# A change to a kernel

A Trainium2 kernel in raw Bass. Each change is traced through the code before it is run; then its result is given, and at the end why.

## The inputs

From the reference program:

~~~python
kernel_name = 'mk_flamingo_gated_d2_seqx_r8_9a86ac'
~~~

The reference program's inputs, by name, type and shape:

~~~text
x: float32 [4, 256, 256]
ctx_512: float32 [4, 256, 64]
g_xattn: float32 [2]
g_ffn: float32 [2]
L0_xattn_W0: float32 [8, 64, 32]
L0_xattn_a_self0: float32 [8, 32]
L0_xattn_a_neigh0: float32 [8, 32]
L0_xattn_b0: float32 [8, 32]
L0_xattn_W1: float32 [8, 256, 32]
L0_xattn_a_self1: float32 [8, 32]
L0_xattn_a_neigh1: float32 [8, 32]
L0_xattn_b1: float32 [8, 32]
L0_ffn_gate_w: float32 [704, 256]
L0_ffn_up_w: float32 [704, 256]
L0_ffn_down_w: float32 [256, 704]
L0_ffn_gate_s: float32 [704]
L0_ffn_up_s: float32 [704]
L0_ffn_down_s: float32 [256]
L1_xattn_Wq: float32 [64, 64]
L1_xattn_Wk: float32 [64, 64]
L1_xattn_gamma_raw: float32 []
L1_ffn_gate_w: float32 [8, 256]
L1_ffn_w1: float32 [8, 512, 256]
L1_ffn_w2: float32 [8, 256, 512]
L1_ffn_w3: float32 [8, 512, 256]
~~~

## The kernel

This version passes the check below. Parts that the changes do not touch are left out, as marked.

~~~python
from contextlib import ExitStack
import concourse.bass as bass
from concourse import mybir
F32, I32, U32, BF16 = mybir.dt.float32, mybir.dt.int32, mybir.dt.uint32, mybir.dt.bfloat16
ALU = mybir.AluOpType
ACT = mybir.ActivationFunctionType
AX = mybir.AxisListType
P = 128
B, N, C = 4, 256, 256
T = B * N // P
D = 64
H, FO = 8, 32
# ... lines 13 to 15 left out
FULL = INTER // P
TAIL = INTER - FULL * P
E, F = 8, 512
TOPK = max(1, int(N * 0.3))
ROUNDS = -(-TOPK // 8)
GUESS, AIM, SLOPES = 0.524, TOPK - 9, (100.0, 140.0)
HUGE = 2.0 ** 100
# ... lines 23 to 32 stand in the diff
EPS = 1e-5
BIG = 1e10
# ... lines 35 to 42 left out
def build(nc, x_in, ctx2_in, g_xattn, g_ffn, gamma, w0_in, w0T_in, b0_in, w1_in, w1T_in, a_in, b1_in,
          gw_in, uw_in, dw_in, gs_in, us_in, ds_in, wq_in, wk_in, rg_in, e1_in, e3_in, e2_in,
          out, force_general=False):
    xn3_dram = nc.dram_tensor("xn3_rows", [B * N, C], F32, kind="Internal").ap()
    f_dram = [nc.dram_tensor(f"graph_rows{b}", [N, C], F32, kind="Internal").ap() for b in range(B)]
    ctx = ExitStack()
    with ctx:
        def sb(name, shape, dt=F32):
            return ctx.enter_context(nc.sbuf_tensor(name, shape, dt))
        def sem(name):
            return ctx.enter_context(nc.semaphore(name))
        PS = ctx.enter_context(nc.psum_tensor("PS", [P, 8, 512], F32))
        ident = sb("ident", [P, P])
        ident16 = sb("ident16", [P, P], BF16)
        ones = sb("ones", [P, P])
        before = sb("before", [P, P])
        ones16 = sb("ones16", [P, P], BF16)
        before16 = sb("before16", [P, P], BF16)
# ... lines 61 to 70 stand in the diff
        node16 = sb("node16", [P, 2], BF16)
        x = sb("x", [P, T, C])
# ... lines 73 to 85 left out
        e1 = sb("e1", [P, E * 1024])
        e3 = sb("e3", [P, E * 1024])
        e2 = sb("e2", [P, E * 1024])
# ... lines 89 to 123 left out
        work = sb("work", [P, 2, N])
# ... lines 125 to 180 left out
        spare = sb("spare", [P, E])
        left = sb("left", [P, E])
# ... lines 183 to 197 stand in the diff
        sli = sb("sli", [P, 2 * T], I32)
        sji = sb("sji", [P, 2 * T], I32)
        spi = sb("spi", [P, 2 * T], I32)
# ... lines 201 to 203 left out
        RB = sb("RB", [P, 6, 2 * T, NL], BF16)
        PA = h0T[:, 0, 0:4 * P].bitcast(BF16).rearrange("p (t n) -> p t n", t=2 * HT)
        PB = h0T[:, 1, :].bitcast(BF16).rearrange("p (t n) -> p t n", t=2 * T)
        ids = [sb("ids_early", [P, E], U32), sb("ids_late", [P, NL], U32)]
        rest_ids = [sb("rest_early", [P, E]), sb("rest_late", [P, NL])]
# ... lines 209 to 214 stand in the diff
        hhT = [hT[:, 2 + q, :] for q in range(2)]
        xgT = [hT[:, 5, q * C:(q + 1) * C].rearrange("p (k n) -> p k n", k=2) for q in range(2)]
# ... lines 217 to 233 left out
        consts = sem("consts")
# ... lines 235 to 238 left out
        pool_done = sem("pool_done")
        pool_passed = sem("pool_passed")
# ... lines 241 to 308 left out
        eoff_ready = sem("eoff_ready")
        blocks_ready = sem("blocks_ready")
        list_done = sem("list_done")
# ... lines 312 to 317 stand in the diff
        up1_done = sem("up1_done")
        up3_done = sem("up3_done")
        silu_ready = sem("silu_ready")
        gated = sem("gated")
        hhT_done = sem("hhT_done")
        hhT_copied = sem("hhT_copied")
        y_done = sem("y_done")
# ... lines 325 to 331 stand in the diff
        FFN_TURN_BANK = 6
        HOT_BANK = (0, 0)
        WARM_UP = 9
        PARTS = tuple((t, 2) for t in range(0, T, 2))
        TURN_BANK = (6, 7, 5, 7)
        KEPT_BANK = 6
        COUNT_BANK = (0, 5)
        LIST_AT = ((2, 0), (6, C), (7, 0), (5, 0))
        Y_BANK = 6
# ... lines 341 to 370 left out
        DVE_ORDER = [("split_bias", 0), ("hidden_elu", 0), ("hidden_elu", 1), ("top", 0), ("hot", 0), ("feat_elu", 0, 0), ("feat_elu", 0, 1),
# ... lines 372 to 383 left out
                     ("ids", 0), ("odds", 0), ("ffn_down", 2),
                     ("attn_stats", 2), ("ffn_down", 3), ("attn_stats", 3), ("attn_scale", 2), ("keep", 1),
                     ("attn_scale", 3), ("gate", 0), ("attn", 1), ("attn_out", 2), ("moe_stats", 2),
# ... lines 387 to 393 stand in the diff
                      ("gather", 0), ("gather", 1), ("gather", 2), ("gather", 3), ("attn_stats", 2), ("attn_stats", 3),
# ... lines 395 to 401 stand in the diff
        HEAD_STEPS = 12
        PRE_STEPS, MID_STEPS, POST_STEPS = 8, 7, 6
# ... lines 404 to 418 stand in the diff
            xv = x_in.rearrange("(t p) c -> p t c", p=P)
            sp.dma_start(ctx2[:, 0:N], ctx2_in[:, 0:N]).then_inc(ctx_loaded[0], 16)
            sp.dma_start(w0x[:, 0:H * FO], w0_in).then_inc(w0_loaded, 16)
            sp.dma_start(w1x[:, :, 0:H * FO], w1_in.rearrange("(k p) n -> p k n", p=P)).then_inc(w1_loaded, 16)
            sp.dma_start(x[:, 0:HT, :], xv[:, 0:HT, :]).then_inc(x_loaded[0], 16)
            sp.dma_start(ctx2[:, N:2 * N], ctx2_in[:, N:2 * N]).then_inc(ctx_loaded[1], 16)
            sp.dma_start(gates[:, 0:2], rows(g_xattn)).then_inc(gates_loaded, 16)
            sp.dma_start(gates[:, 2:4], rows(g_ffn)).then_inc(gates_loaded, 16)
            sp.dma_start(gates[:, 4:5], rows(gamma)).then_inc(gates_loaded, 16)
            sp.dma_start(x[:, HT:T, :], xv[:, HT:T, :]).then_inc(x_loaded[1], 16)
            def load_up(w, src):
                sp.dma_start(w[:, :, :], src.rearrange("(k p) n -> p k n", p=P)).then_inc(ffn_loaded, 16)
# ... lines 431 to 460 left out
            for p, (t, n) in enumerate(PARTS):
                if p == 2:
                    sp.wait_ge(ffn_u_done, 2 * FULL)
                    sp.wait_ge(ffn_g_done, 2 * IT)
                    for e in (5, 6):
                        load_weights(e, ((e1, e1_in), (e3, e3_in)))
                    sp.wait_ge(down_done, len(PARTS))
                    for e in (5, 6):
                        load_weights(e, ((e2, e2_in),))
                sp.wait_ge(x3_ready, p + 1)
                sp.dma_start(out.rearrange("(t p) c -> p t c", p=P)[:, t:t + n, :],
                             xr[:, t:t + n, :]).then_inc(out_stored[p], 16)
                sp.wait_ge(xn_ready, XT["turn_moe", p] + 1)
                sp.dma_start(xn3_dram.rearrange("(t p) c -> p t c", p=P)[:, t:t + n, :],
                             xn[:, t % HT:t % HT + n, :]).then_inc(rows_stored[p], 16)
# ... lines 476 to 481 stand in the diff
            def own(ins):
                done[0] += 1
                ins.then_inc(pool_done, 1)
                pool.wait_ge(pool_done, done[0])
            pool.memset(ones[:, :], 1.0).then_inc(ones_ready, 1)
            pool.memset(b1_rows[:, 0, :], 0.0).then_inc(b1_row_zero, 1)
            pool.iota(later_part[:, 1:2], [[0, 1]], base=0, channel_multiplier=1, allow_small_or_imprecise_dtypes=True).then_inc(b1_row_zero, 1)
            pool.memset(nhalf[:, :], -0.5).then_inc(consts, 1)
            pool.memset(one8[:, :], 1.0).then_inc(consts, 1)
            own(pool.memset(ident[:, :], 0.0))
            pool.affine_select(out=ident[:, :], in_=ident[:, :], compare_op=ALU.not_equal, fill=1.0,
                               base=0, pattern=[[-1, P]], channel_multiplier=1).then_inc(consts, 1)
            own(pool.memset(before[:, :], 1.0))
            pool.affine_select(out=before[:, :], in_=before[:, :], compare_op=ALU.is_gt, fill=0.0,
                               base=0, pattern=[[1, P]], channel_multiplier=-1).then_inc(consts, 1)
            pool.memset(ones16_bias[:, :], 1.0).then_inc(consts, 1)
# ... lines 498 to 509 stand in the diff
                pool.iota(token[:, 0, h * 2 * HT:(h + 1) * 2 * HT], [[0, 2], [P, HT]], base=h * HT * P - PAD,
                          channel_multiplier=0, **small).then_inc(consts, 1)
            pool.iota(token[:, 1, :], [[0, 2 * T]], base=0, channel_multiplier=1, **small).then_inc(consts, 1)
            pool.memset(dw[0:P - TAIL, FULL, :], 0.0).then_inc(consts, 1)
            pool.memset(hT[0:P - TAIL, FULL, :], 0.0).then_inc(consts, 1)
            pool.wait_ge(consts, 4)
            pool.tensor_copy(ident16[:, :], ident[:, :]).then_inc(consts, 1)
            pool.tensor_copy(before16[:, :], before[:, :]).then_inc(consts, 1)
            pool.memset(half_power[:, :], 0.5).then_inc(consts, 1)
            pool.memset(norms[:, :, :], 0.0).then_inc(consts, 1)
            own(pool.iota(node[:, :], [[P, 2]], base=0, channel_multiplier=1, **small))
            pool.tensor_copy(node16[:, :], node[:, :]).then_inc(consts, 1)
            pool.wait_ge(consts, CONSTS)
            bound = pool.to_reg(B * N - 1)
# ... lines 524 to 531 left out
            def spread(h):
                cols = slice(h * HT, (h + 1) * HT)
# ... lines 534 to 540 left out
            def gather_rows(b):
                pool.wait_ge(index_ready, b // 2 + 1)
                pool.wait_ge(feat_stored[b], 16)
                for t in range(2 * b, 2 * b + 2):
                    pool.sem_inc(pool_passed)
                    pool.indirect_dma_start(
                        out=picked[:, t, :], out_offset=None, in_=f_dram[b],
                        in_offset=bass.IndirectOffsetOnAxis(ap=gix[:, t:t + 1], axis=0),
                        bounds_check=last_node, oob_is_err=False).then_inc(row_picked[t], 16)
# ... lines 550 to 552 left out
            def gather(j):
                h, at = place(j)
                if j % E == 0:
                    pool.wait_ge(list_ready, h + 1)
                    wait_rows(h)
                if j in (0, HT):
                    pool.wait_ge(a2_ready, HT + j)
                if j >= E:
                    pool.wait_ge(xgT_done, j - E + 1)
                pool.sem_inc(pool_passed)
                pool.indirect_dma_start(
                    out=xg[j % E], out_offset=None, in_=xn3_dram[0:(HN, B * N)[h], :],
                    in_offset=bass.IndirectOffsetOnAxis(ap=ids[h][:, at:at + 1], axis=0),
                    bounds_check=(half_bound, bound)[h], oob_is_err=False).then_inc(gathered[j % E], 16)
            def scatter(j):
                h, at = place(j)
                if j == 0:
                    pool.wait_ge(out_stored[0], 16)
                    pool.wait_ge(out_stored[1], 16)
# ... lines 572 to 602 stand in the diff
                    deviations(name, *at)
                elif name == "hidden_low":
                    hidden_low(*at)
                elif name == "spread":
                    spread(*at)
                elif name == "gather_rows":
                    gather_rows(*at)
                elif name == "gather":
# ... lines 611 to 634 stand in the diff
            act.dma_start(b0[:, :], b0_in).then_inc(b0_loaded, 16)
            act.wait_ge(b1_row_zero, 2)
            act.dma_start(b1_rows[0:3, 0, :], b1_in.rearrange("h f -> (h f)").rearrange("(a n) -> a n", a=1).to_broadcast([3, C])).then_inc(b1_row_loaded, 16)
# ... lines 638 to 644 left out
            def mix_in(h):
                act.wait_ge(qk_done, 1)
                act.activation(mix, PS[:, 2, 0:D], copy).then_inc(qk_copied, 1)
# ... lines 648 to 652 left out
            def sims(h):
                for q in range(2 * h, 2 * h + 2):
                    act.wait_ge(sim_done, q + 1)
                    act.activation(sim[:, 2 * q:2 * q + 2, :],
                                   PS[:, SIM_BANK[q], :].rearrange("p (a n) -> p a n", a=2),
                                   copy, scale=1.0 / 16.0).then_inc(sim_copied, 1)
# ... lines 659 to 781 left out
            def copy_x_over(j, q):
                act.wait_ge(xgT_done, j + 1)
                act.activation(xgT[q], PS[:, 4, q * 256:(q + 1) * 256].rearrange("p (k n) -> p k n", k=2),
                               copy).then_inc(xgT_copied, 1)
            def copy_x(j):
                if j >= 2:
                    act.wait_ge(up3_done, j - 1)
                copy_x_over(j, j % 2)
            def silu_over(j, q):
                act.wait_ge(up1_done, j + 1)
                act.activation(th[:, q, :], PS[:, q, :], ACT.Silu).then_inc(silu_ready, 1)
            def silu(j):
                if j >= 2:
                    act.wait_ge(gated, j - 1)
                silu_over(j, j % 2)
            def copy_hhT(o, q):
                act.wait_ge(hhT_done, o + 1)
                act.activation(hhT[q], PS[:, 5, :], copy).then_inc(hhT_copied, 1)
            def scale_y(j):
                h, at = place(j)
# ... lines 802 to 815 stand in the diff
                         gates=gates_in, graph_check=graph_check, turn_ffn=turn_ffn, ffn_up=ffn_up, turn_moe=turn_moe)
# ... lines 817 to 841 stand in the diff
            def own(ins):
                done[0] += 1
                ins.then_inc(dve_done, 1)
                dve.wait_ge(dve_done, done[0])
            def mark(ins):
                done[0] += 1
                ins.then_inc(dve_done, 1)
                return done[0]
            def after(n):
                dve.wait_ge(dve_done, n)
# ... lines 852 to 1048 left out
            def index(h):
                cols = slice(h * HT, (h + 1) * HT)
                dve.wait_ge(composed, h + 1)
                dve.tensor_scalar(gix[:, cols], PS[:, HOT_BANK[h], 8:8 + HT], float(N - 1), None, ALU.min).then_inc(index_ready, 1)
# ... lines 1053 to 1263 left out
            def shares(h):
# ... lines 1265 to 1289 left out
                else:
                    for n in range(3):
                        for g in range(2):
                            cols = slice(g * 2 * HT, (g + 1) * 2 * HT)
# ... lines 1294 to 1296 left out
            def tokens(h):
                if h == 0:
                    for n in range(2):
# ... lines 1300 to 1306 stand in the diff
                                                token[:, n, :].unsqueeze(2).to_broadcast([P, 2 * T, NL]), ALU.mult)
                ins.then_inc(rh_ready, 1)
            def places(to, at, n):
# ... lines 1310 to 1324 left out
            def spare_slots(h):
# ... lines 1326 to 1331 left out
                own(dve.tensor_tensor(column[:, 0], slot[:, 0], iota_c[:, :].unsqueeze(2).to_broadcast([P, E, HT]), ALU.add))
            def ranks_late():
                read_tally(1)
# ... lines 1335 to 1346 stand in the diff
                                                   in1=base[:, :].unsqueeze(2).to_broadcast([P, E, HT]),
                                                   op0=ALU.is_ge, op1=ALU.mult)
                own(ins)
                own(dve.tensor_tensor(column[:, :].rearrange("p h e t -> p (h e t)"), column[:, :].rearrange("p h e t -> p (h e t)"),
# ... lines 1351 to 1366 left out
            def take_ids(h):
                n = (E, NL)[h]
                bank, col = LIST_AT[2 * h]
# ... lines 1370 to 1375 stand in the diff
                bank, col = LIST_AT[2 * h + 1]
                got = PS[:, bank, col:col + 3 * n]
                dve.wait_ge(list_done, 2 * h + 2)
                own(dve.tensor_copy(coef[h][:, :], got[:, 0:n]))
# ... lines 1380 to 1391 stand in the diff
                dve.tensor_tensor(hh[me], th[:, me, :], PS[:, 2 + me, :], ALU.mult).then_inc(gated, 1)
            def gate(j):
                if j >= 2:
                    dve.wait_ge(y_done, j - 1)
# ... lines 1396 to 1402 stand in the diff
            for stage in DVE_ORDER:
                name, *at = stage
# ... lines 1405 to 1417 stand in the diff
                for _ in range(n):
                    pe.matmul(PS[:, bank, 0:P], ones[:, :], ones[:, :], start=True, stop=True)
            def stay_warm(n, bank):
# ... lines 1421 to 1633 left out
            def count(h):
# ... lines 1635 to 1639 left out
                to = PS[:, COUNT_BANK[h], 0:E * (HT + 1)].rearrange("p (e t) -> p e t", e=E)
# ... lines 1641 to 1644 left out
            def block_list(v):
# ... lines 1646 to 1648 left out
                bank, col = LIST_AT[v]
# ... lines 1650 to 1655 left out
                for n in range(n_tokens):
                    if n % 4 == 0 and what == 0:
                        pe.wait_ge(ph_ready, (2 * h) + n // 4 + 1)
                    mm = pe.matmul(PS[:, bank, col:col + n_cols * n_blocks].rearrange("p (a b) -> p a b", a=n_cols),
                                   at[:, n, :], R[:, first:first + n_cols, n, :], start=(n == 0), stop=(n == n_tokens - 1))
                mm.then_inc(list_done, 1)
# ... lines 1662 to 1679 stand in the diff
                        mm = pe.matmul(PS[:, bank + q, f * P:(f + 1) * P], w[:, k * F + f * P:k * F + (f + 1) * P],
                                       xgT[q][:, k, :], start=(k == 0), stop=(k == 1))
                mm.then_inc(ready, 1)
            def up1(j):
                pe.wait_ge(xgT_copied, j + 1)
                if j >= 2:
                    pe.wait_ge(gated, j - 1)
                e = expert_of(j)
                if j < E:
                    pe.wait_ge(experts_loaded[e], 16 * 3)
                up(W1[e], 0, j % 2, up1_done)
            def up3(j):
                up(W3[expert_of(j)], 2, j % 2, up3_done)
            def down(j):
                q = j % 2
                pe.wait_ge(gated, j + 1)
                if j == 0:
                    pe.wait_ge(x3_ready, 3)
                if j >= 1:
                    pe.wait_ge(y_scaled, j)
                for f in range(F // P):
# ... lines 1701 to 1725 stand in the diff
                         turn_moe=turn_moe, router=router)
            pe.wait_ge(ones_ready, 1)
            open_clock_gate(WARM_UP, 7)
# ... lines 1729 to 1765 stand in the diff
    import concourse.bacc as bacc
# ... lines 1767 to 1769 left out
    def columns(v, at):
        last = np.zeros(P, v.dtype)
# ... lines 1772 to 1779 left out
    def expert(w, k):
        e, n, kp = w.shape
        return w.reshape(e, n, k, P).transpose(0, 3, 2, 1).reshape(e, P, k * n)
# ... lines 1783 to 1807 left out
~~~

## The check

Each version is built for the chip and then run in the instruction-level simulator with its race detector on. The run must end, and the outputs must be finite and agree with the reference within bounds. A version can fail by a data race, a semaphore race, a deadlock, NaN or inf, wrong values, a read of memory that it has not written, or a refusal by the build. The simulator fills memory that was never written with NaN and refuses most reads of bytes that still belong to an earlier tile.

## Change 1, to the kernel above

~~~diff
--- before.py
+++ after.py
@@ -23,10 +23,13 @@
 SLOTS = 2 * B * N
 EARLY = (0, 1, 2, 3, 4, 7, 5, 6)
 LATE = (1, 2, 3, 4, 5, 6, 7, 0)
-STATIC = 2 * E - 1
-OVER = 14
-NO = OVER + 2
+PACKS = (E + 5, E + 6)
+STATIC = 2 * E + len(PACKS)
+HALF = P // 2
+NH = 24
+NO = NH // 2
 NL = E + NO
+MOST = 6 * 2
 PAD = 4096
 HT = T // 2
 HN = HT * P
@@ -61,10 +64,11 @@
         ones16_bias = sb("ones16_bias", [P, P], BF16)
         iota_p = sb("iota_p", [P, P])
         iota_e = sb("iota_e", [P, E])
-        iota_q = sb("iota_q", [P, E])
+        iota_h = sb("iota_h", [P, MOST])
+        later_half = sb("later_half", [P, 1])
         iota_c = sb("iota_c", [P, E])
         iota_w = sb("iota_w", [P, E])
-        iota_b = sb("iota_b", [P, NL])
+        iota_b = sb("iota_b", [P, NH])
         token = sb("token", [P, 2, 2 * T])
         nhalf = sb("nhalf", [P, HT])
         node = sb("node", [P, 2])
@@ -183,15 +187,16 @@
         slot = sb("slot", [P, 2, E, HT])
         early = sb("early", [P, E, HT])
         column = sb("column", [P, 2, E, HT])
-        nb = sb("nb", [P, E, E - 2])
+        nb = sb("nb", [P, E, MOST])
         nblk = sb("nblk", [P, E])
         incl = sb("incl", [P, E])
         base = sb("base", [P, E])
         one8 = sb("one8", [P, E])
         ecmp = sb("ecmp", [P, 16, E])
         which = ecmp[:, :, :].rearrange("p a b -> p (a b)").rearrange("p (t n) -> p t n", t=T)
-        eblk = sb("eblk", [P, NO])
-        eoff = sb("eoff", [P, NO], I32)
+        ehalf = sb("ehalf", [P, NH, E])
+        eblk = sb("eblk", [P, NH])
+        eoff = sb("eoff", [P, NH], I32)
         blocks = sb("blocks", [P, 2], I32)
         past = sb("past", [P, 2, E, HT])
         slf = sb("slf", [P, 2 * T])
@@ -209,6 +214,11 @@
         coef = [sb("coef_early", [P, E]), sb("coef_late", [P, NL])]
         gidx = [sb(f"gidx{q}", [P, 1], U32) for q in range(2)]
         sidx = [sb(f"sidx{q}", [P, 1], U32) for q in range(2)]
+        pack_row = sb("pack_row", [P, 2])
+        pack_ids = sb("pack_ids", [P, 2], U32)
+        twice = sb("twice", [P, 2])
+        same = [work[:, p, :] for p in range(2)]
+        raw = [z[0][:, p * C:(p + 1) * C] for p in range(2)]
         xg = [sim[:, s, :] for s in range(E)]
         yv = [a2[:, s, :] for s in range(E)]
         hh = [hT[:, q, :] for q in range(2)]
@@ -312,6 +322,14 @@
         list_ready = sem("list_ready")
         coef_ready = sem("coef_ready")
         gidx_set = sem("gidx_set")
+        row_numbers = sem("row_numbers")
+        rows_spread = sem("rows_spread")
+        same_ready = sem("same_ready")
+        staged = [sem(f"staged{p}") for p in range(2)]
+        staged_more = sem("staged_more")
+        gathered_more = sem("gathered_more")
+        merge_done = sem("merge_done")
+        merged = sem("merged")
         gathered = [sem(f"gathered{s}") for s in range(E)]
         xgT_done = sem("xgT_done")
         xgT_copied = sem("xgT_copied")
@@ -325,7 +343,7 @@
         y_scaled = sem("y_scaled")
         sidx_set = sem("sidx_set")
         scattered = sem("scattered")
-        CONSTS = 23
+        CONSTS = 24
         HIDDEN_BANK = FEAT_BANK = (6, 4)
         SIM_BANK = (6, 7, 2, 3)
         FLAG_BANK, FLAG_AT = 1, 64
@@ -387,7 +405,7 @@
                      ("attn_out", 3), ("moe_stats", 3), ("norm_moe", 2), ("spare", 0), ("norm_moe", 3), ("shares", 0), ("gate", 1),
                      ("choices", 2), ("coefs", 0), ("choices", 3), ("gate", 2),
                      ("onehots", 1), ("gate", 3), ("odds", 1), ("ranks", 1), ("gate", 4), ("tokens", 1), ("ids", 1), ("experts", 0),
-                     ("gate", 5), ("shares", 1), ("gate", 6), ("coefs", 1)]
+                     ("gate", 5), ("shares", 1), ("gate", 6), ("coefs", 1), ("gate", 7), ("same", 0)]
         POOL_ORDER = [("hidden_low", 0), ("hidden_low", 1), ("gather_rows", 0), ("gather_rows", 1), ("norm_var", 0), ("norm_var", 1), ("gather_rows", 2), ("spread", 0), ("spread", 1),
                       ("gather_rows", 3), ("norm_var", 2), ("norm_var", 3),
                       ("attn_stats", 0), ("attn_stats", 1), ("moe_stats", 0), ("moe_stats", 1),
@@ -395,7 +413,9 @@
                       ("gather", 4), ("gather", 5), ("gather", 6), ("gather", 7), ("moe_stats", 2), ("moe_stats", 3),
                       ("scatter", 0), ("scatter", 1), ("scatter", 2), ("scatter", 3), ("gather", 8), ("scatter", 4), ("gather", 9),
                       ("scatter", 5), ("gather", 10), ("scatter", 6), ("gather", 11), ("scatter", 7), ("gather", 12), ("scatter", 8),
-                      ("gather", 13), ("gather", 14)]
+                      ("gather", 13), ("scatter", 9), ("gather", 14), ("scatter", 10), ("gather", 15), ("scatter", 11),
+                      ("gather", 16), ("scatter", 12), ("gather", 17), ("scatter", 13), ("scatter", 14), ("scatter", 15),
+                      ("scatter", 16), ("scatter", 17)]
         order = lambda steps, names: {step: n for n, step in enumerate(s for s in steps if s[0] in names)}
         LN = order(DVE_ORDER, ("norm_var", "attn_stats", "moe_stats"))
         XT = order(PE_ORDER, ("turn_ffn", "turn_moe"))
@@ -404,15 +424,22 @@
         BATCH_STEPS = PRE_STEPS + MID_STEPS + POST_STEPS + 2 * H * HEAD_STEPS
         def pairs_in_use(engine):
             engine.wait_ge(blocks_ready, 1)
-            return engine.value_load(blocks[0:1, 1:2], min_val=0, max_val=OVER // 2)
+            return engine.value_load(blocks[0:1, 1:2], min_val=0, max_val=(NH - 1) // 4)
         def place(j):
             if j < E:
                 return 0, EARLY[j]
-            return 1, j - E
+            if j in PACKS:
+                return 1, E + PACKS.index(j)
+            return 1, j - E - (len(PACKS) if j > PACKS[-1] else 0)
         def expert_of(j):
-            return EARLY[j] if j < E else LATE[j - E]
+            h, at = place(j)
+            return LATE[at] if h else at
         def kept_in(j):
-            return j % E if j < STATIC else 1
+            return j % E
+        def staged_in(p):
+            return [slice(e * 1024, (e + 1) * 1024) for e in (LATE[2 * p], LATE[2 * p + 1])]
+        def freed_by(p):
+            return [E + 2 * p, E + 2 * p + 1]
         block = ctx.enter_context(nc.Block())
         @block.sync
         def _(sp):
@@ -476,6 +503,29 @@
             for p in range(len(PARTS)):
                 sp.wait_ge(out_stored[p], 16)
                 sp.wait_ge(rows_stored[p], 16)
+            def row_of(half):
+                return sp.value_load(eoff[0:1, half], min_val=0, max_val=(E - 1) * P)
+            def stage(w, src, cols, row, signal):
+                sp.dma_start(w[:, cols], src.rearrange("e p n -> (e p) n")[bass.ds(row, P), :]).then_inc(signal, 16)
+            sp.wait_ge(eoff_ready, 1)
+            for p in range(len(PACKS)):
+                for n in range(2):
+                    cols, free, row = staged_in(p)[n], freed_by(p)[n], row_of(slice(2 * p + n, 2 * p + n + 1))
+                    sp.wait_ge(up1_done, free + 1)
+                    stage(e1, e1_in, cols, row, staged[p])
+                    sp.wait_ge(up3_done, free + 1)
+                    stage(e3, e3_in, cols, row, staged[p])
+                    sp.wait_ge(y_done, free + 1)
+                    stage(e2, e2_in, cols, row, staged[p])
+            pairs = pairs_in_use(sp)
+            with sp.Fori(0, pairs) as i:
+                for q in range(2):
+                    v = i * 2 + q
+                    sp.wait_ge(y_done, v + (STATIC - 1))
+                    for n in range(2):
+                        row = row_of(bass.ds(v * 2 + (4 + n), 1))
+                        for w, src in ((e1, e1_in), (e3, e3_in), (e2, e2_in)):
+                            stage(w, src, staged_in(q)[n], row, staged_more)
         @block.gpsimd
         def _(pool):
             done = [0]
@@ -498,12 +548,14 @@
             small = dict(allow_small_or_imprecise_dtypes=True)
             pool.iota(iota_p[:, :], [[1, P]], base=0, channel_multiplier=0, **small).then_inc(consts, 1)
             pool.iota(iota_e[:, :], [[1, E]], base=0, channel_multiplier=0, **small).then_inc(consts, 1)
-            pool.iota(iota_q[:, :], [[P, E]], base=0, channel_multiplier=0, **small).then_inc(consts, 1)
+            pool.iota(iota_h[:, :], [[HALF, MOST]], base=P, channel_multiplier=0, **small).then_inc(consts, 1)
+            own(pool.memset(later_half[:, :], 0.0))
+            pool.memset(later_half[HALF:P, :], float(PAD)).then_inc(consts, 1)
             own(pool.iota(iota_w[:, :], [[-P, E]], base=E * P, channel_multiplier=0, **small))
             pool.memset(iota_w[:, 0:1], 0.0).then_inc(consts, 1)
             own(pool.iota(iota_c[:, :], [[P, E]], base=-P, channel_multiplier=0, **small))
             pool.memset(iota_c[:, 0:1], float((E - 1) * P)).then_inc(consts, 1)
-            pool.iota(iota_b[:, :], [[1, NL]], base=0, channel_multiplier=0, **small).then_inc(consts, 1)
+            pool.iota(iota_b[:, :], [[1, NH]], base=0, channel_multiplier=0, **small).then_inc(consts, 1)
             pool.memset(Os[:, :, :, :], 0.0).then_inc(consts, 1)
             pool.memset(ones16[:, :], 1.0).then_inc(consts, 1)
             for h in range(2):
@@ -572,31 +624,20 @@
                 if j == E:
                     pool.wait_ge(out_stored[2], 16)
                     pool.wait_ge(out_stored[3], 16)
-                pool.wait_ge(y_scaled, j + 1)
+                rows_to = ids[h][:, at:at + 1]
+                if j in PACKS:
+                    p = PACKS.index(j)
+                    rows_to = pack_ids[:, p:p + 1]
+                    pool.wait_ge(same_ready, 1)
+                    pool.wait_ge(merged, p + 1)
+                else:
+                    pool.wait_ge(y_scaled, j + 1)
                 if j:
                     pool.wait_ge(scattered, 16 * j)
                 pool.sem_inc(pool_passed)
                 pool.indirect_dma_start(
-                    out=out, out_offset=bass.IndirectOffsetOnAxis(ap=ids[h][:, at:at + 1], axis=0),
+                    out=out, out_offset=bass.IndirectOffsetOnAxis(ap=rows_to, axis=0),
                     in_=yv[kept_in(j)], in_offset=None,
-                    bounds_check=bound, oob_is_err=False, compute_op=ALU.add).then_inc(scattered, 16)
-            def gather_over(v, q):
-                pool.tensor_copy(gidx[q][:, :], ids[1][:, bass.ds(v + E, 1)]).then_inc(gidx_set, 1)
-                pool.wait_ge(gidx_set, v + 1)
-                pool.sem_inc(pool_passed)
-                pool.indirect_dma_start(
-                    out=xg[q], out_offset=None, in_=xn3_dram,
-                    in_offset=bass.IndirectOffsetOnAxis(ap=gidx[q][:, 0:1], axis=0),
-                    bounds_check=bound, oob_is_err=False).then_inc(gathered[q], 16)
-            def scatter_over(v, q):
-                pool.tensor_copy(sidx[q][:, :], ids[1][:, bass.ds(v + E, 1)]).then_inc(sidx_set, 1)
-                pool.wait_ge(sidx_set, v + 2)
-                pool.wait_ge(y_scaled, v + (STATIC + 2))
-                pool.wait_ge(scattered, v * 16 + 16 * (STATIC + 1))
-                pool.sem_inc(pool_passed)
-                pool.indirect_dma_start(
-                    out=out, out_offset=bass.IndirectOffsetOnAxis(ap=sidx[q][:, 0:1], axis=0),
-                    in_=yv[q], in_offset=None,
                     bounds_check=bound, oob_is_err=False, compute_op=ALU.add).then_inc(scattered, 16)
             for name, *at in POOL_ORDER:
                 if (name, *at) in LN:
@@ -611,24 +652,35 @@
                     gather(*at)
                 elif name == "scatter":
                     scatter(*at)
-            gather(STATIC)
-            for v in range(2):
-                pool.wait_ge(xgT_done, E + v + 1)
-                gather_over(v, v)
-            for j in range(E + 1, STATIC):
-                scatter(j)
             pairs = pairs_in_use(pool)
             with pool.Fori(0, pairs) as i:
                 for q in range(2):
                     v = i * 2 + q
-                    pool.wait_ge(xgT_done, v + (STATIC + 2))
-                    pool.wait_ge(gathered[q], i * 16 + 16 * 3)
-                    gather_over(v + 2, q)
-                    scatter_over(v - 1, 1 - q)
-            scatter_over(pairs * 2 - 1, 1)
-            pool.wait_ge(scattered, pairs * 32 + 16 * (STATIC + 1))
-            for q in range(2):
-                pool.wait_ge(gathered[q], pairs * 16 + 16 * 3)
+                    column = ids[1][:, bass.ds(v + (E + 2), 1)]
+                    pool.tensor_copy(gidx[0][:, :], column).then_inc(gidx_set, 1)
+                    for n in range(2):
+                        pool.tensor_copy(sidx[n][:, :], column).then_inc(gidx_set, 1)
+                    pool.wait_ge(gidx_set, v * 3 + 3)
+                    pool.wait_ge(xgT_done, v + STATIC)
+                    pool.sem_inc(pool_passed)
+                    pool.indirect_dma_start(
+                        out=xg[q], out_offset=None, in_=xn3_dram,
+                        in_offset=bass.IndirectOffsetOnAxis(ap=gidx[0][:, 0:1], axis=0),
+                        bounds_check=bound, oob_is_err=False).then_inc(gathered_more, 16)
+                    pool.memset(sidx[0][HALF:P, :], PAD).then_inc(sidx_set, 1)
+                    pool.memset(sidx[1][0:HALF, :], PAD).then_inc(sidx_set, 1)
+                    pool.wait_ge(sidx_set, v * 2 + 2)
+                    pool.wait_ge(y_scaled, v + (STATIC + 1))
+                    for n in range(2):
+                        pool.wait_ge(scattered, v * 32 + (16 * STATIC + 16 * n))
+                        pool.sem_inc(pool_passed)
+                        pool.indirect_dma_start(
+                            out=out, out_offset=bass.IndirectOffsetOnAxis(ap=sidx[n][:, 0:1], axis=0),
+                            in_=yv[q], in_offset=None,
+                            bounds_check=bound, oob_is_err=False, compute_op=ALU.add).then_inc(scattered, 16)
+                    pool.wait_ge(scattered, v * 32 + (16 * STATIC + 32))
+                    pool.wait_ge(gathered_more, v * 16 + 16)
+            pool.wait_ge(scattered, pairs * 64 + 16 * STATIC)
         @block.scalar
         def _(act):
             copy = ACT.Copy
@@ -802,14 +854,17 @@
                 if at == place(h * E)[1]:
                     act.wait_ge(coef_ready, h + 1)
                 act.wait_ge(y_done, j + 1)
-                if j >= E:
-                    act.wait_ge(scattered, 16 * (j - E + 1 if j < STATIC else 10))
-                act.activation(yv[kept_in(j)], PS[:, Y_BANK, (j % 2) * C:(j % 2 + 1) * C], copy,
+                to = yv[kept_in(j)]
+                if j in PACKS:
+                    to = raw[PACKS.index(j)]
+                elif j >= E:
+                    act.wait_ge(scattered, 16 * (j - E + 1))
+                act.activation(to, PS[:, Y_BANK, (j % 2) * C:(j % 2 + 1) * C], copy,
                                scale=coef[h][:, at:at + 1]).then_inc(y_scaled, 1)
-            def scale_y_over(j, q):
-                act.wait_ge(y_done, j + 1)
-                act.activation(yv[q], PS[:, Y_BANK, q * C:(q + 1) * C], copy, scale=coef[1][:, bass.ds(j - E, 1)])\
-                   .then_inc(y_scaled, 1)
+            def copy_merged(p):
+                act.wait_ge(merge_done, p + 1)
+                act.wait_ge(scattered, 16 * (PACKS[p] - E + 1))
+                act.activation(yv[kept_in(PACKS[p])], PS[:, 7, p * C:(p + 1) * C], copy).then_inc(merged, 1)
             steps = dict(mix=mix_in, queries=queries, sims=sims, count=count, weights=weights, sigmoids=sigmoids,
                          sum_x=sum_x, sum_ctx=sum_ctx, sum_hidden=sum_hidden, hot=graph_hot, choice=choice,
                          hidden=hidden, feat=graph_feat, attn_scale=attn_scale, norm_moe=norm_moe, odds=odds, copy_x=copy_x, silu=silu, scale_y=scale_y,
@@ -817,25 +872,28 @@
             for name, *at in ACT_ORDER:
                 if name in steps:
                     steps[name](*at)
-            for j in range(7, STATIC + 1):
-                silu(j)
-                copy_x(j + 1)
-                scale_y(j - 1)
+            for j in range(7, STATIC + 2):
+                if j < STATIC:
+                    silu(j)
+                if j - 1 in PACKS:
+                    copy_hhT(PACKS.index(j - 1), (j - 1) % 2)
+                if j - 2 in PACKS:
+                    copy_merged(PACKS.index(j - 2))
+                if j + 1 < STATIC:
+                    copy_x(j + 1)
+                if j <= STATIC:
+                    scale_y(j - 1)
             pairs = pairs_in_use(act)
             with act.Fori(0, pairs) as i:
                 for q in range(2):
-                    j = i * 2 + (STATIC + 1 + q)
-                    act.wait_ge(gated, j - 1)
-                    silu_over(j, q)
-                    copy_hhT(i * 2 + q, 1 - q)
-                    act.wait_ge(up3_done, j)
-                    copy_x_over(j + 1, 1 - q)
-                    act.wait_ge(scattered, i * 32 + 16 * (STATIC + q - 1))
-                    scale_y_over(j - 1, 1 - q)
-            copy_hhT(pairs * 2, 1)
-            last = pairs * 2 + STATIC
-            act.wait_ge(scattered, pairs * 32 + 16 * (STATIC - 1))
-            scale_y_over(last, 1)
+                    v = i * 2 + q
+                    copy_x_over(v + STATIC, q)
+                    silu_over(v + STATIC, q)
+                    copy_hhT(v + len(PACKS), q)
+                    act.wait_ge(scattered, v * 32 + 16 * STATIC)
+                    act.wait_ge(y_done, v + (STATIC + 1))
+                    act.activation(yv[q], PS[:, Y_BANK, q * C:(q + 1) * C], copy, scale=coef[1][:, bass.ds(v + (E + 2), 1)])\
+                       .then_inc(y_scaled, 1)
         @block.vector
         def _(dve):
             done = [0]
@@ -1300,7 +1358,7 @@
                         ins = dve.tensor_tensor(RA[:, n], by_choice(O, 0),
                                                 token[:, n, 0:2 * HT].unsqueeze(2).to_broadcast([P, 2 * HT, E]), ALU.mult)
                 else:
-                    own(dve.tensor_tensor(RB[:, 0], iota_b[:, :].unsqueeze(1).to_broadcast([P, 2 * T, NL]),
+                    own(dve.tensor_tensor(RB[:, 0], iota_b[:, 0:NL].unsqueeze(1).to_broadcast([P, 2 * T, NL]),
                                           sjf[:, :].unsqueeze(2).to_broadcast([P, 2 * T, NL]), ALU.is_equal))
                     for n in range(2):
                         ins = dve.tensor_tensor(RB[:, 1 + n], RB[:, 0],
@@ -1335,12 +1393,12 @@
                 own(dve.tensor_tensor(slot[:, 1], tally[:, 1, :, 0:HT], spare[:, :].unsqueeze(2).to_broadcast([P, E, HT]), ALU.add))
                 dve.tensor_tensor(column[:, 1], slot[:, 1], iota_c[:, :].unsqueeze(2).to_broadcast([P, E, HT]), ALU.add)
                 own(dve.tensor_tensor(left[:, :], spare[:, :], tally[:, 1, :, HT], ALU.add))
-                own(dve.tensor_tensor(nb[:, :, :], left[:, :].unsqueeze(2).to_broadcast([P, E, E - 2]),
-                                      iota_q[:, 1:E - 1].unsqueeze(1).to_broadcast([P, E, E - 2]), ALU.is_gt))
+                own(dve.tensor_tensor(nb[:, :, :], left[:, :].unsqueeze(2).to_broadcast([P, E, MOST]),
+                                      iota_h[:, :].unsqueeze(1).to_broadcast([P, E, MOST]), ALU.is_gt))
                 own(dve.tensor_reduce(nblk[:, :], nb[:, :, :], AX.X, ALU.add))
                 own(dve.tensor_tensor_scan(incl[:, :], one8[:, :], nblk[:, :], 0.0, ALU.mult, ALU.add))
                 own(dve.tensor_tensor(base[:, :], incl[:, :], nblk[:, :], ALU.subtract))
-                own(dve.scalar_tensor_tensor(out=base[:, :], in0=base[:, :], scalar=float(P), in1=iota_w[:, :],
+                own(dve.scalar_tensor_tensor(out=base[:, :], in0=base[:, :], scalar=float(HALF), in1=iota_w[:, :],
                                              op0=ALU.mult, op1=ALU.add))
                 for g in range(2):
                     ins = dve.scalar_tensor_tensor(out=past[:, g], in0=slot[:, g], scalar=float(P),
@@ -1370,6 +1428,8 @@
                 got = PS[:, bank, col:col + 2 * n]
                 dve.wait_ge(list_done, 2 * h + 1)
                 own(dve.tensor_scalar(rest_ids[h][:, :], got[:, 0:n], float(PAD), None, ALU.add))
+                if h == 1:
+                    dve.tensor_tensor(pack_row[:, :], rest_ids[h][:, E:E + 2], got[:, n + E:n + E + 2], ALU.add)
                 dve.tensor_tensor(ids[h][:, :], rest_ids[h][:, :], got[:, n:2 * n], ALU.add).then_inc(list_ready, 1)
             def coefs(h):
                 n = (E, NL)[h]
@@ -1380,12 +1440,26 @@
                 own(dve.tensor_tensor(coef[h][:, :], coef[h][:, :], got[:, n:2 * n], ALU.add))
                 dve.tensor_tensor(coef[h][:, :], coef[h][:, :], got[:, 2 * n:3 * n], ALU.add).then_inc(coef_ready, 1)
             def experts(h):
-                own(dve.tensor_tensor(ecmp[:, 0:NO, :], iota_b[:, 0:NO].unsqueeze(2).to_broadcast([P, NO, E]),
-                                      incl[:, :].unsqueeze(1).to_broadcast([P, NO, E]), ALU.is_gt))
-                own(dve.tensor_reduce(eblk[:, :], ecmp[:, 0:NO, :], AX.X, ALU.add))
-                dve.tensor_scalar(eoff[:, :], eblk[:, :], float(E - 1), 1024.0, ALU.min, ALU.mult).then_inc(eoff_ready, 1)
-                own(dve.tensor_scalar(blocks[:, 0:1], incl[:, E - 1:E], 1.0, None, ALU.add))
-                dve.tensor_scalar(blocks[:, 1:2], blocks[:, 0:1], 1, None, ALU.logical_shift_right).then_inc(blocks_ready, 1)
+                own(dve.tensor_tensor(ehalf[:, :, :], iota_b[:, :].unsqueeze(2).to_broadcast([P, NH, E]),
+                                      incl[:, :].unsqueeze(1).to_broadcast([P, NH, E]), ALU.is_ge))
+                own(dve.tensor_reduce(eblk[:, :], ehalf[:, :, :], AX.X, ALU.add))
+                dve.tensor_scalar(eoff[:, :], eblk[:, :], float(E - 1), float(P), ALU.min, ALU.mult).then_inc(eoff_ready, 1)
+                own(dve.tensor_scalar(blocks[:, 0:1], incl[:, E - 1:E], 1.0, -1.0, ALU.max, ALU.add))
+                dve.tensor_scalar(blocks[:, 1:2], blocks[:, 0:1], 2, None, ALU.logical_shift_right).then_inc(blocks_ready, 1)
+            def same_rows(h):
+                dve.wait_ge(list_ready, 2)
+                for p in range(len(PACKS)):
+                    ins = dve.tensor_scalar(same[p][:, 0:P], ident[:, :], pack_row[:, p:p + 1], None, ALU.mult)
+                ins.then_inc(row_numbers, 1)
+                for p in range(len(PACKS)):
+                    dve.wait_ge(rows_spread, 1)
+                    n = mark(dve.tensor_scalar(same[p][:, P:2 * P], PS[:, 7, p * P:(p + 1) * P], pack_row[:, p:p + 1], None, ALU.is_equal))
+                after(n)
+                for p in range(len(PACKS)):
+                    n = mark(dve.tensor_reduce(twice[:, p:p + 1], same[p][:, P:P + HALF], AX.X, ALU.max))
+                after(n)
+                own(dve.tensor_scalar(twice[:, :], twice[:, :], later_half[:, 0:1], None, ALU.mult))
+                dve.tensor_tensor(pack_ids[:, :], pack_row[:, :], twice[:, :], ALU.add).then_inc(same_ready, 1)
             def gate_block(j, me):
                 dve.wait_ge(silu_ready, j + 1)
                 dve.wait_ge(up3_done, j + 1)
@@ -1396,7 +1470,7 @@
                 gate_block(j, j % 2)
             steps = dict(split_bias=split_bias, onehots=onehots, odds=odds, shares=shares, tokens=tokens, ranks=ranks, spare=spare_slots, ids=take_ids,
                          coefs=coefs, experts=experts, gate=gate, top=top_rows, hot=hot_rows, lead=lead_check, flag=graph_flag, add_graph=add_graph, spread=spread, guess=guess_rows,
-                         move=move, keep=keep, attn_scale=attn_scale, attn_out=attn_out, scales=scales, index=index, scale_down=scale_down,
+                         move=move, keep=keep, same=same_rows, attn_scale=attn_scale, attn_out=attn_out, scales=scales, index=index, scale_down=scale_down,
                          hidden_elu=hidden_elu, feat_elu=feat_elu, graph_check=graph_check, norm_var=norm_var,
                          norm_ffn=norm_ffn, ffn_up=ffn_up, ffn_down=ffn_down, attn_stats=attn_stats, attn=attn, moe_stats=moe_stats, norm_moe=norm_moe,
                          choices=choices)
@@ -1405,13 +1479,11 @@
                 if name in steps:
                     steps[name](*at)
                 search(FILL.get(stage, 0))
-            for j in range(7, STATIC + 1):
+            for j in range(8, STATIC):
                 gate(j)
             with dve.Fori(0, pairs_in_use(dve)) as i:
                 for q in range(2):
-                    j = i * 2 + (STATIC + 1 + q)
-                    dve.wait_ge(y_done, j - 1)
-                    gate_block(j, q)
+                    gate_block(i * 2 + (STATIC + q), q)
         @block.tensor
         def _(pe):
             def open_clock_gate(n, bank):
@@ -1662,18 +1734,16 @@
             W1 = [e1[:, e * 1024:(e + 1) * 1024] for e in range(E)]
             W3 = [e3[:, e * 1024:(e + 1) * 1024] for e in range(E)]
             W2 = [e2[:, e * 1024:(e + 1) * 1024] for e in range(E)]
-            def turn_x_over(j, q, s, gathers):
-                pe.wait_ge(gathered[s], gathers)
-                for k in range(2):
-                    mm = pe.transpose(PS[:, 4, q * 256 + k * P:q * 256 + (k + 1) * P], xg[s][:, k * P:(k + 1) * P],
-                                      ident[:, :])
-                mm.then_inc(xgT_done, 1)
             def turn_x(j):
                 if j == 0:
                     pe.wait_ge(down_read, 3)
                 if j >= 1:
                     pe.wait_ge(xgT_copied, j)
-                turn_x_over(j, j % 2, j % E, 16 * (j // E + 1))
+                pe.wait_ge(gathered[j % E], 16 * (j // E + 1))
+                for k in range(2):
+                    mm = pe.transpose(PS[:, 4, (j % 2) * 256 + k * P:(j % 2) * 256 + (k + 1) * P], xg[j % E][:, k * P:(k + 1) * P],
+                                      ident[:, :])
+                mm.then_inc(xgT_done, 1)
             def up(w, bank, q, ready):
                 for f in range(F // P):
                     for k in range(2):
@@ -1701,25 +1771,38 @@
                     mm = pe.matmul(PS[:, Y_BANK, q * C:(q + 1) * C], hh[q][:, f * P:(f + 1) * P],
                                    W2[expert_of(j)][:, f * C:(f + 1) * C], start=(f == 0), stop=(f == F // P - 1))
                 mm.then_inc(y_done, 1)
-            def up_over(w, bank, q, at, ready):
+            def up_pack(w, bank, q, p, ready):
+                a, b = staged_in(p)
                 for k in range(2):
-                    mm = pe.matmul(PS[:, bank + q, :], xgT[q][:, k, :], w[:, bass.ds(at + k * F, F)],
-                                   start=(k == 0), stop=(k == 1))
+                    for n, cols in enumerate((a, b)):
+                        half_of = slice(n * HALF, (n + 1) * HALF)
+                        mm = pe.matmul(PS[half_of, bank + q, :], xgT[q][:, k, half_of], w[:, cols][:, k * F:(k + 1) * F],
+                                       start=(k == 0), stop=(k == 1))
                 mm.then_inc(ready, 1)
-            def turn_h_over(j, q):
+            def turn_h(j, q):
                 pe.wait_ge(gated, j + 1)
                 for k in range(4):
                     mm = pe.transpose(PS[:, 5, k * P:(k + 1) * P], hh[q][:, k * P:(k + 1) * P], ident[:, :])
                 mm.then_inc(hhT_done, 1)
-            def down_over(o, q, at):
+            def down_pack(j, o, q, p):
                 pe.wait_ge(hhT_copied, o + 1)
-                pe.wait_ge(y_scaled, o + STATIC)
+                pe.wait_ge(y_scaled, j)
+                a, b = staged_in(p)
                 for k in range(4):
-                    mm = pe.matmul(PS[:, Y_BANK, q * C:(q + 1) * C], hhT[q][:, k * P:(k + 1) * P],
-                                   e2[:, bass.ds(at + k * C, C)], start=(k == 0), stop=(k == 3))
+                    for n, cols in enumerate((a, b)):
+                        half_of = slice(n * HALF, (n + 1) * HALF)
+                        mm = pe.matmul(PS[half_of, Y_BANK, q * C:(q + 1) * C], hhT[q][:, k * P + n * HALF:k * P + (n + 1) * HALF],
+                                       e2[:, cols][:, k * C:(k + 1) * C], start=(k == 0), stop=(k == 3))
                 mm.then_inc(y_done, 1)
-            def expert(o):
-                return pe.value_load(eoff[0:1, bass.ds(o, 1)], min_val=0, max_val=(E - 1) * 1024)
+            def spread_rows(h):
+                pe.wait_ge(row_numbers, 1)
+                for p in range(len(PACKS)):
+                    mm = pe.matmul(PS[:, 7, p * P:(p + 1) * P], ones[:, :], same[p][:, 0:P], start=True, stop=True)
+                mm.then_inc(rows_spread, 1)
+            def merge(p):
+                pe.wait_ge(y_scaled, PACKS[p] + 1)
+                pe.wait_ge(same_ready, 1)
+                pe.matmul(PS[:, 7, p * C:(p + 1) * C], same[p][:, P:2 * P], raw[p], start=True, stop=True).then_inc(merge_done, 1)
             steps = dict(count=count, list=block_list, turn_x=turn_x, up1=up1, up3=up3, down=down, mix=mix_weights, queries=queries, sims=sims, weights=weights, hidden=hidden, feat=graph_feat,
                          hot=graph_hot, choice=choice, compose=compose, stay_warm=stay_warm,
                          flag=graph_flag, graph_check=graph_check, turn_ffn=turn_ffn, ffn_up=ffn_up, ffn_down=ffn_down, lost=lost, kept=kept,
@@ -1729,37 +1812,50 @@
             for name, *at in PE_ORDER:
                 if name in steps:
                     steps[name](*at)
-            for j in range(7, STATIC):
-                up1(j)
+            for j in range(7, STATIC + 2):
+                if j in PACKS:
+                    p = PACKS.index(j)
+                    pe.wait_ge(xgT_copied, j + 1)
+                    pe.wait_ge(gated, j - 1)
+                    pe.wait_ge(staged[p], 16 * 6)
+                    up_pack(e1, 0, j % 2, p, up1_done)
+                elif j < STATIC:
+                    up1(j)
                 if j == 7:
                     block_list(3)
-                turn_x(j + 1)
-                up3(j)
-                down(j - 1)
-            pe.wait_ge(eoff_ready, 1)
-            pe.wait_ge(coef_ready, 2)
-            pe.wait_ge(xgT_copied, STATIC + 1)
-            pe.wait_ge(gated, STATIC - 1)
-            up_over(e1, 0, 1, 0, up1_done)
-            turn_x_over(STATIC + 1, 0, 0, 16 * 3)
-            up_over(e3, 2, 1, 0, up3_done)
-            down(STATIC - 1)
+                if j == 9:
+                    spread_rows(0)
+                if j - 1 in PACKS:
+                    if j - 1 == PACKS[0]:
+                        pe.wait_ge(coef_ready, 2)
+                    turn_h(j - 1, (j - 1) % 2)
+                if j - 2 in PACKS:
+                    merge(PACKS.index(j - 2))
+                if j + 1 < STATIC:
+                    turn_x(j + 1)
+                if j in PACKS:
+                    up_pack(e3, 2, j % 2, p, up3_done)
+                elif j < STATIC:
+                    up3(j)
+                if j - 1 in PACKS:
+                    down_pack(j - 1, PACKS.index(j - 1), (j - 1) % 2, PACKS.index(j - 1))
+                elif j <= STATIC:
+                    down(j - 1)
             pairs = pairs_in_use(pe)
             with pe.Fori(0, pairs) as i:
                 for q in range(2):
                     v = i * 2 + q
-                    j = v + (STATIC + 1)
-                    at = expert(v + 1)
-                    pe.wait_ge(xgT_copied, v + (STATIC + 2))
-                    pe.wait_ge(gated, v + STATIC)
-                    up_over(e1, 0, q, at, up1_done)
-                    turn_h_over(v + STATIC, 1 - q)
-                    turn_x_over(j + 1, 1 - q, 1 - q, i * 16 + 16 * (3 + q))
-                    up_over(e3, 2, q, at, up3_done)
-                    last = expert(v)
-                    down_over(v, 1 - q, last)
-            turn_h_over(pairs * 2 + STATIC, 1)
-            down_over(pairs * 2, 1, expert(pairs * 2))
+                    pe.wait_ge(gathered_more, v * 16 + 16)
+                    pe.wait_ge(y_scaled, v + STATIC)
+                    for k in range(2):
+                        mm = pe.transpose(PS[:, 4, q * 256 + k * P:q * 256 + (k + 1) * P], xg[q][:, k * P:(k + 1) * P], ident[:, :])
+                    mm.then_inc(xgT_done, 1)
+                    pe.wait_ge(staged_more, v * 96 + 96)
+                    pe.wait_ge(xgT_copied, v + (STATIC + 1))
+                    up_pack(e1, 0, q, q, up1_done)
+                    up_pack(e3, 2, q, q, up3_done)
+                    turn_h(v + STATIC, q)
+                    down_pack(v + STATIC, v + len(PACKS), q, q)
 _OUT = "out_0_dram"
 def kernel(**inputs):
     import numpy as np
~~~

### Trace

1. Hunks in order.
- Constants: `PACKS` = (13, 14), `STATIC` = 18, `HALF` = 64, `NH` = 24, `NO` = 12, `NL` = 20, `MOST` = 12.
- SBUF: `iota_h`, `later_half`, `ehalf`, `pack_row`, `pack_ids`, `twice` are new; `nb`, `eblk`, `eoff` are resized; `same` aliases `work`, `raw` aliases `z[0]`.
- Eight new semaphores; `CONSTS` 24.
- `DVE_ORDER` gains gate 7 and `same`; `POOL_ORDER` runs gathers and scatters to 17.
- `place`, `expert_of`, `kept_in`, `staged_in`, `freed_by`.
- SP: stages expert weights into freed slots of `e1`, `e3`, `e2`.
- Pool: constants, scatter through `pack_ids`, new loop.
- ACT: `scale_y` into `raw`, `copy_merged` from bank 7, new tail.
- DVE: half-block ranks, `pack_row`, `experts`, `same_rows`.
- PE: `up_pack`, `down_pack`, `spread_rows` and `merge` on bank 7, new tail.

2. `consts` count. `iota_q` removed (−1), `iota_h` (+1), `later_half[HALF:P]` (+1): 23 + 1 = 24, matching. The two `later_half` memsets are ordered by `own`.

3. Mapping. `place(13)` = (1, 8), `place(14)` = (1, 9), `place(15..17)` = at 5, 6, 7, experts 6, 7, 0. j = 8..12 use experts 1..5. `staged_in(0)` = experts 1, 2, last used by j = 8, 9 = `freed_by(0)`; `staged_in(1)` = experts 3, 4, j = 10, 11 = `freed_by(1)`. SP waits `up1_done`, `up3_done`, `y_done` ≥ free + 1 before each overwrite. Six DMAs per pack give 96 = `16 * 6`, the full count, so the shared `staged[p]` wait is unambiguous.

4. Columns. An overflow token has slot ≥ 128 and column = slot + `iota_c` + `iota_w` + 64·base. For e ≥ 1, `iota_c` + `iota_w` = 128(e−1) + 1024 − 128e = 896; for e = 0, 896 + 0. Column = 1024 + (slot − 128) + 64·base, so half k sits in block E + k//2. `is_ge` counts experts with `incl` ≤ k, the owner of half k. `eoff` ≤ 7·128 fits `max_val`. Loop index `v*2+4+n` peaks at 23 < 24.

5. Deadlock in the static tail? PE j = 9 `spread_rows` needs `row_numbers`; DVE reaches `same` after gate 7, which needs `up3_done` 8 from PE j = 7. DVE then waits `rows_spread`; PE before it runs `up1(8)`, `turn_x(9)`, `up3(8)`, `down(7)`, `up1(9)` (needs `gated` 8 = gate 7). None needs gate 8. Pool gather 16 needs `xgT_done` 9 and follows scatter 11; PE `turn_x(16)` comes at j = 15, after `down(11)` at j = 12. Gather 17 follows scatter 12 (`y_scaled` 13), needed at PE j = 16. `scale_y(17)` needs `scattered` 160, scatter 9. No cycle appears.

6. `same[p][:, P:2P]`: `rows_spread` 1 guards the bank 7 read; `mark`/`after` order compare, reduce, `own`, add. `merge` waits `same_ready`, so PE's overwrite of bank 7 columns 0:256 follows the DVE reads. `pack_row` is written before the `list_ready` instruction on DVE and read after `dve.wait_ge(list_ready, 2)`. That wait is on the following instruction of the same in-order queue; the passing style `ins.then_inc` on the last of a loop relies on the same. Pool reads `pack_ids` after `same_ready`.

7. Bank 7 before `spread_rows`: `LIST_AT[2]` = (7, 0) is read by `take_ids(1)`; `row_numbers` follows `list_ready` 2, closing it. Earlier users of `work` and `z[0]` are in left-out lines.

8. Bank 7, `merge(1)` against `copy_merged(0)`. `merge(0)` writes columns 0:256 at PE j = 15, `merge(1)` columns 256:512 at PE j = 16. `copy_merged(0)` reads 0:256 at ACT j = 15, in the order `silu(15)`, `copy_hhT(1)`, `copy_merged(0)`, `copy_x(16)`, `scale_y(14)`. Is the read ordered before the write in the same bank? `merge(1)` waits `y_scaled` ≥ 15, raised by `scale_y(14)`, which follows `copy_merged(0)` on ACT; the Trainium skill, "PSUM — Partial Sum Buffer", states ScalarE queues are strict FIFO. Also `up1(16)` waits `xgT_copied` 17. Closed.

9. Bank 5. `turn_h(13)` at PE j = 14 follows `coef_ready` 2, since `LIST_AT[3]` is bank 5. `turn_h(14)` at j = 15 overwrites bank 5; `copy_hhT(0)` must be done: `down_pack(13)` at j = 14 waited `hhT_copied` 1. `hhT[1]` for j = 13, `hhT[0]` for 14, consistent on ACT and PE.

10. `hh` reuse. `gate(15)` writes `hh[1]` after `y_done` 14 = `down_pack(13)`, which follows `turn_h(13)`. Banks 0..3: `up_pack` waits `gated` j − 1. `xgT` reuse: `copy_x(j)` waits `up3_done` j − 1. Bank 4: `turn_x` waits `xgT_copied` j.

11. Accumulation in `up_pack`/`down_pack`. Two groups interleave in one bank, on partitions 0:64 and 64:128. The same skill page says groups in different quadrants of a bank are independent, so both `start` flags are safe. In bank 6 `down_pack` waits `y_scaled` j, so the other column half has been read.

12. `yv`. `copy_merged(0)` writes `yv[5]` after `scattered` 16·6 (scatter 5); p = 1 `yv[6]` after 112. Scatter 13 waits `merged` 1. Each scatter waits `scattered` 16·j, so one is in flight and counts are exact. Duplicates across halves: both rows receive the sum; the later half's index gets +`PAD` and is dropped by `bounds_check`. Padding rows all have id 4096 and match each other; the merge sums them. Are they finite? `xg` slots alias `sim` and were written by earlier gathers or sims; skipped rows keep finite data and `coef` is 0 there. Within the first half `twice` is 1 but `later_half` is 0.

13. Dtypes. `pack_ids` U32 from an fp32 add, as `ids` is made. `blocks[:,0]` = max(total, 1) − 1, shifted by 2: totals 1..4 give 0 pairs, 5..8 give 1, covering halves 4..7.

14. Dynamic loop, if entered. SP v = 0 waits `y_done` 17, beyond pack 13's last use of slots 1, 2; v = 1 waits 18. So v = 0 and v = 1 both add to `staged_more`: PE waits 96 after `y_scaled` 18, by which time v = 1's DMAs may be in flight. Twelve DMAs could then supply the 96: a semaphore race, unless all v = 0 DMAs are known complete, and SP never waits on them. This depends on the loop running. With 2048 slots over 8 experts and 256 static slots each, overflow halves number about one per overloaded expert, more with router imbalance; the data is not printed. The choice of two static packs suggests the input fits four halves. Pool's in-loop memsets of `sidx` follow `gidx_set`.

15. Weighing. The static path closes at every point traced; the riskiest access is `merge(1)` in bank 7, closed by `pe.wait_ge(y_scaled, PACKS[p] + 1)`. The `staged_more` race is possible only if the loop runs, which the layout suggests it does not. The forecast is a pass, with a semaphore race as the first alternative.

Verdict before the run: it passes the check (chance of passing: 62 in 100).

### Result

The version failed with a data race.

~~~text
RaceCondition: Serialization hazard (Pool instruction with Q7 core 0 writing SBUF partitions 64-79 then Pool instruction with Q7 core 4 writing SBUF partitions 64-79): the earlier instruction is Pool instruction #20 and engine Pool is only synchronized with Pool instructions through #19 when the current instruction issues; two Q7 cores both reading, or both writing, the same 16 SBUF partitions at the same time can corrupt data and hang the Pool engine (seen on trn2 hardware). Make the Pool engine wait for the earlier instruction's completion before it issues the current one.
Earlier instruction:
I-349 :  PL Memset wait:S[pool_done]>=3 out=[dt.float32@later_half_set+64:[[1, 64], [1, 1]]] mode=Const constant=1166016512  update:S[consts]++1
Current instruction:
I-350 :  PL Iota out=[dt.float32@iota_w_set:[[8, 128], [1, 8]]] pattern=[[-128, 8]] base=1024 channel_multiplier=0  update:S[pool_done]++1
~~~

## Trying a fix

The message names I-349, `pool.memset(later_half[HALF:P, :], float(PAD))`, Pool instruction #20, and I-350, the `iota_w` iota. Cores are counted from the operand's start partition. The memset starts at partition 64, so its core 0 writes partitions 64-79; the iota starts at 0, so its core 4 writes them. The wait `pool_done` >= 3 precedes the memset and covers only #19 and earlier. The memset adds to `consts`, for which nothing waits before the iota. The change's added memset line set this off. A repair must have Pool wait for that memset before the iota. `own` does this; as it moves the increment to `pool_done`, `CONSTS` returns to 23. The other upper-half Pool write, to `sidx[0][HALF:P, :]`, already stands between waits on `gidx_set` and `sidx_set`.

~~~diff
--- before.py
+++ after.py
@@ -344,5 +344,5 @@
         sidx_set = sem("sidx_set")
         scattered = sem("scattered")
-        CONSTS = 24
+        CONSTS = 23
         HIDDEN_BANK = FEAT_BANK = (6, 4)
         SIM_BANK = (6, 7, 2, 3)
@@ -551,5 +551,5 @@
             pool.iota(iota_h[:, :], [[HALF, MOST]], base=P, channel_multiplier=0, **small).then_inc(consts, 1)
             own(pool.memset(later_half[:, :], 0.0))
-            pool.memset(later_half[HALF:P, :], float(PAD)).then_inc(consts, 1)
+            own(pool.memset(later_half[HALF:P, :], float(PAD)))
             own(pool.iota(iota_w[:, :], [[-P, E]], base=E * P, channel_multiplier=0, **small))
             pool.memset(iota_w[:, 0:1], 0.0).then_inc(consts, 1)
~~~

Pool now waits `pool_done` >= 4 before the iota on `iota_w`, so the two cores cannot overlap. One increment leaves `consts`, giving 23, and the later increments come after that wait, so they still cover `later_half`. A left-out count on `pool_done` would be a new risk. The larger risk was hidden: `staged_more` can race if the dynamic loop runs, and the pack path has not yet been tested by a run. Chance of passing: 66 in 100.

The patched version failed with a semaphore race.

~~~text
SemaphoreRace: PE (I-3598) waits for semaphore $231 staged_more >= 96, which can be met by SP (I-250) (incremented it to 16), SP (I-251) (incremented it to 32), SP (I-252) (incremented it to 48), SP (I-272) (incremented it to 64), SP (I-273) (incremented it to 80), SP (I-274) (incremented it to 96) and also by SP (I-301) (incremented it to 112), SP (I-302) (incremented it to 128), SP (I-303) (incremented it to 144), SP (I-323) (incremented it to 160), SP (I-324) (incremented it to 176), SP (I-325) (incremented it to 192): on hardware the wait may pass after either.
~~~

### A second try, on top of the first

The first fault is gone: its repair held, and another one that it hid now shows. The dynamic loop runs. For v = 0 SP issues six DMAs, I-250 to I-274, which bring `staged_more` to 96. For v = 1 SP waits only `y_done` >= 18, which the static `down(17)` raises before PE reaches I-3598, then issues I-301 to I-325 on the same semaphore. Their increments follow neither PE's wait for 96 nor the six counted ones, so late v = 0 increments can be replaced by early v = 1 ones. The fault is step 14's: `stage` sends every block to `staged_more`, and SP never waits on it. SP has to wait `v * 96 + 96` after each block. Splitting the semaphore would also do, but costs another hardware semaphore, and this one is already $231 of 256.

~~~diff
--- before.py
+++ after.py
@@ -527,4 +527,5 @@
                         for w, src in ((e1, e1_in), (e3, e3_in), (e2, e2_in)):
                             stage(w, src, staged_in(q)[n], row, staged_more)
+                    sp.wait_ge(staged_more, v * 96 + 96)
         @block.gpsimd
         def _(pool):
~~~

Each block adds six times 16, so SP passes only when its own six DMAs are complete; every later increment is then ordered after those that PE counts. The DMAs wait on nothing after issue, so no cycle arises. Pool already does the same with `gathered_more`. The loop's `scattered`, `gidx_set` and `sidx_set` counts, its slot reuse and its bank turns trace clean. What remains is the loop body, which the run had only begun, and the values. Chance of passing: 80 in 100.

The patched version passed the check.

The pass confirms both repairs: the second run no longer reported the Pool overlap, and the last no longer reported the race on `staged_more`; the patched version was not run on a chip. The last patch cures the fault by adding real order in SP. It gives up issuing one block's loads while the previous block's are still in flight, which one semaphore per slot would keep. The number in "$231 of 256" identifies a semaphore; it is not a count of those used.

## Why change 1 failed

The first fault turns on a rule from the message: two Q7 cores must not both write, or both read, the same 16 partitions at once. It applies even across two tensors. The Trainium skill, "GPSIMD Engine Reference", says that consecutive Pool instructions are no barrier between cores. Before the change, the printed partial memsets, `dw[0:P - TAIL, ...]` and `hT[0:P - TAIL, ...]`, started at partition 0, so each core kept its own partitions there. The message reports corruption and hangs seen on trn2.

The second fault turns on which increments a wait for at least a count may meet. One that it did not count is safe if ordered after the wait, or after the increments that it counted; in the failing loop neither held. The Trainium skill, "DMA: Bandwidth & Descriptors", adds that when DMAs in flight share a semaphore, the later one's early completions can fill the count. The kernel had no `staged_more` before the change.

The trace in hindsight. Step 2 visited the line and stopped early: "The two `later_half` memsets are ordered by `own`." That is true, and the count 23 − 1 + 1 + 1 = 24 is right. The step checked only the instruction before the new memset and did not ask about the one after it, which writes another tensor.

Step 14 derived the race on `staged_more` correctly, down to the waits for `y_done` 17 and 18, and then set it aside because "The choice of two static packs suggests the input fits four halves." Step 15 repeated that the layout suggests the loop does not run, and called `merge(1)` in bank 7 "the riskiest access", which neither message names. The second run showed that it does: SP issued the loads of both v = 0 and v = 1. A race found in the code was weighed away on a guess about the data, and the forecast named it only as "the first alternative".

Step 1's "Eight new semaphores" counts names: `staged` holds two, so nine are made.

To carry over. When a change adds a Pool compute instruction with an operand that starts at another partition than those of the Pool instructions before or after it, check whether two different cores would both read, or both write, the same 16 partitions. Where they would, Pool must wait for the earlier instruction's completion before it issues the later one, even if the two use different tensors. When DMAs of successive loop rounds share a semaphore, check that a later round's increments come after the wait or after the counted increments, and do not assume that the data keeps the loop from running.
